# A change to a kernel

A Trainium2 kernel in Tile for eight cores. Each change is traced through the code before it is run; then its result is given, and at the end why.

## The inputs

From the reference program:

~~~python
kernel_name = 'mk_sandwich_d1_jaxref_r8_477394'
~~~

The reference program's inputs, by name, type and shape, before any split over the cores:

~~~text
L0_attn_x: bfloat16 [1, 2048, 256]
L0_attn_w_qkv: bfloat16 [256, 768]
L0_attn_w_o: bfloat16 [256, 256]
L0_ffn_ln_w: bfloat16 [256]
L0_ffn_ff_ln_w: bfloat16 [256]
L0_ffn_wq: bfloat16 [256, 2048]
L0_ffn_wk: bfloat16 [256, 512]
L0_ffn_wv: bfloat16 [256, 512]
L0_ffn_wo: bfloat16 [2048, 256]
L0_ffn_gate_w: bfloat16 [256, 8]
L0_ffn_w1: bfloat16 [8, 256, 896]
L0_ffn_w3: bfloat16 [8, 256, 896]
L0_ffn_w2: bfloat16 [8, 896, 256]
~~~

## The kernel

This version passes the check below.

~~~python
import numpy as np
from contextlib import ExitStack
import concourse.bass as bass
import concourse.tile as tile
from concourse import mybir, masks
FP = mybir.dt.float32
BF = mybir.dt.bfloat16
HF = mybir.dt.float16
I32 = mybir.dt.int32
AF = mybir.ActivationFunctionType
OP = mybir.AluOpType
AX = mybir.AxisListType
GROUPS = [list(range(8))]
L1_SHIFT = -2.0
L1_MEAN, L1_HI = 2.0 ** -12, 1e9
L2_SHIFT = (-20.0, -65.0, -80.0)
L2_LO, L2_HI = 1e-30, 1e35
EPS = 1e-5
NR = 4
def input_shard_spec():
    return {}
def _tables():
    pos = (8 * np.arange(256)[None, :] + np.arange(8)[:, None]).astype(np.float32)
    inv1 = (1.0 / 10000.0 ** (np.arange(0, 16, 2, dtype=np.float32) / 16)).astype(np.float32)
    f1 = inv1[(np.arange(128) % 16) % 8]
    a1 = (pos[:, None, :] * f1[None, :, None]).astype(np.float32)
    t1 = np.stack([np.cos(a1), np.sin(a1)], axis=2)
    inv2 = (1000000.0 ** (-np.arange(0, 128, 2, dtype=np.float32) / 128)).astype(np.float32)
    f2 = inv2[np.arange(128) % 64]
    a2 = (pos[:, None, :] * f2[None, :, None]).astype(np.float32)
    sg = np.where(np.arange(128) < 64, 1.0, -1.0).astype(np.float32)[None, :, None]
    t2 = np.stack([np.cos(a2), np.sin(a2) * sg], axis=2)
    r = np.arange(128) // 16
    ik = np.arange(128) % 16
    m = np.zeros((8, 128, 4, 16), np.float32)
    for c in range(8):
        iq = np.arange(16)[None, :]
        ok = (ik[:, None] < iq) | ((ik[:, None] == iq) & (r[:, None] <= c))
        m[c] = np.where(ok, 0.0, -60000.0)[:, None, :]
    hm = (np.arange(128)[:, None] // 16 == np.arange(8)[None, :]).astype(np.float32)
    kg = (128 * np.arange(4)[:, None, None] + np.arange(8)[None, :, None] + 8 * np.arange(16)[None, None, :]).reshape(-1)
    kg = np.broadcast_to(kg, (128, 512))
    qg = (8 * (np.arange(128)[None, :, None, None] + 128 * np.arange(2)[None, None, :, None])
          + np.arange(8)[:, None, None, None] - 512 * np.arange(4)[None, None, None, :]).reshape(8, 128, 8)
    c_ = np.ascontiguousarray
    return (c_(t1.reshape(8, 128, 512).astype(np.float32)), c_(t2.reshape(8, 128, 512).astype(np.float16)),
            c_(m.astype(np.float16)), c_(hm), c_(kg.astype(np.float16)), c_(qg.astype(np.float32)))
def kernel(tc, ins, outs):
    nc = tc.nc
    out = outs[0]
    t1, t2, mk, hm, kg, qg = _tables()
    t1d = nc.inline_tensor(t1, name="rope1_tab")
    t2d = nc.inline_tensor(t2, name="rope2_tab")
    mkd = nc.inline_tensor(mk, name="mask_tab")
    hmd = nc.inline_tensor(hm, name="hm_tab")
    kgd = nc.inline_tensor(kg, name="key_tab")
    qgd = nc.inline_tensor(qg, name="query_tab")
    with ExitStack() as st:
        const = st.enter_context(tc.tile_pool(name="const", bufs=1))
        work = st.enter_context(tc.tile_pool(name="work", bufs=2))
        wpool = st.enter_context(tc.tile_pool(name="wts", bufs=NR))
        dram = st.enter_context(tc.tile_pool(name="dram", bufs=1, space=bass.MemoryType.DRAM))
        psS = st.enter_context(tc.tile_pool(name="psS", bufs=4, space=bass.MemoryType.PSUM))
        psG = st.enter_context(tc.tile_pool(name="psG", bufs=2, space=bass.MemoryType.PSUM))
        psA = st.enter_context(tc.tile_pool(name="psA", bufs=1, space=bass.MemoryType.PSUM))
        TAG = dict(K1r0="kr", K1r1="kr1", wo2="kr", K1h0="kh0", K2h1="kh0",
                   qx0="qx0", qx1="qx1", QT1="qx0", wqkv="QT0", wrot="wv2", rt1="wk2")
        def kt_(shape, dt, name):
            return const.tile(shape, dt, name=name, tag=TAG.get(name, name))
        def pS(shape, dt=FP, name="s"):
            return psS.tile(shape, dt, name=name, tag="S")
        def pG(shape, dt=FP, name="g"):
            return psG.tile(shape, dt, name=name, tag="G")
        K1r = [kt_([128, 8, 256], HF, f"K1r{t}") for t in range(2)]
        K2r = [kt_([128, 8, 512], HF, f"K2r{t}") for t in range(2)]
        V1h = [kt_([128, 8, 272], HF, f"V1h{t}") for t in range(2)]
        V2h = [kt_([128, 8, 512], HF, f"V2h{t}") for t in range(2)]
        oall = [dram.tile([128, 8, 256], BF, name=f"oall{t}") for t in range(2)]
        fgr = const.tile([128, 8, 2], HF, name="fgr")
        opened = ExitStack()
        cc = opened.enter_context(tc.collective(
            replica_groups=GROUPS, sems=11,
            shared_outs=[x[:] for x in K1r + K2r + V1h + V2h + oall + [fgr]]))
        sems = list(cc.sems)
        inc = {}
        def bcast(i, dst, src, pattern):
            inc[i] = cc.remote_dma_broadcast_einops(dst, src, remote_sem=sems[i], repeat=pattern,
                                                     sizes={"k": 8} if "k" in pattern else None)
        def arrive(i, dst):
            cc.wait_inc(sems[i], inc[i], acquire=[dst])
        pid = nc.sync.partition_id()
        xo = kt_([128, 2, 256], BF, "xo")
        xv = ins["L0_attn_x"][0, :, :].rearrange("(t p c) d -> p t (c d)", p=128, c=8)
        nc.sync.dma_start(out=xo[:], in_=xv[:, :, bass.ds(pid * 256, 256)])
        wqkv = kt_([128, 2, 768], BF, "wqkv")
        nc.scalar.dma_start(out=wqkv[:], in_=ins["L0_attn_w_qkv"][:, :].rearrange("(k p) n -> p k n", p=128))
        rt1 = kt_([128, 2, 256], FP, "rt1")
        nc.sync.dma_start(out=rt1[:], in_=t1d[bass.ds(pid, 1), :, :].rearrange("o p (a i) -> p (o a) i", a=2))
        hmt = kt_([128, 8], FP, "hmt")
        nc.scalar.dma_start(out=hmt[:], in_=hmd[:, :])
        hmh = kt_([128, 8], HF, "hmh")
        nc.vector.tensor_copy(hmh[:], hmt[:])
        mask = kt_([128, 4, 16], HF, "mask")
        nc.sync.dma_start(out=mask[:], in_=mkd[bass.ds(pid, 1), :, :, :].rearrange("o p a i -> p (o a) i"))
        qgt = kt_([128, 8], FP, "qgt")
        nc.sync.dma_start(out=qgt[:], in_=qgd[bass.ds(pid, 1), :, :].rearrange("o p a -> p (o a)"))
        ident = kt_([128, 128], HF, "ident")
        masks.make_identity(nc, ident[:])
        identf = kt_([128, 128], FP, "identf")
        masks.make_identity(nc, identf[:])
        ones = kt_([128, 1], BF, "ones")
        nc.vector.memset(ones[:], 1.0)
        mhalf = kt_([128, 2], FP, "mhalf")
        nc.gpsimd.memset(mhalf[:], -0.5)
        thr = kt_([128, 2], FP, "thr")
        nc.gpsimd.tensor_scalar(thr[:], qgt[:].rearrange("p (t c) -> p t c", c=4)[:, :, 0], 1.0, L1_MEAN, OP.add, OP.mult)
        def bn(src, mv):
            s6 = work.tile([128, 6], FP, name="s6")
            nc.vector.bn_stats(out=s6[:], in_=src)
            nc.vector.bn_aggr(out=mv, in_=s6[:])
        def pow_half(dst, src, n):
            nc.gpsimd.tensor_tensor(dst, src, mhalf[:, 0:n], OP.pow)
        def rsqrt(var_ap, nm):
            t = work.tile([128, 1], FP, name="rv")
            nc.vector.tensor_scalar(t[:], var_ap, EPS, None, OP.add)
            r = work.tile([128, 1], FP, name=f"rs_{nm}")
            pow_half(r[:], t[:], 1)
            return r
        def transpose2(src, dst, pool, scale=None):
            p = pool([128, 2, 128], HF, "tp")
            for k in range(2):
                nc.tensor.transpose(p[:, k, :], src[:, k * 128:(k + 1) * 128], ident[:])
            if scale is None:
                nc.vector.tensor_copy(dst[:], p[:])
            else:
                for k in range(2):
                    nc.vector.tensor_scalar(dst[:, k, :], p[:, k, :], scale[:, k:k + 1], None, OP.mult)
        wrot = kt_([128, 2, 512], BF, "wrot")
        w4 = wqkv[:, :, 0:512].rearrange("p k (h two j) -> p k h two j", two=2, j=8)
        r4 = wrot[:].rearrange("p k (h two j) -> p k h two j", two=2, j=8)
        for k in range(2):
            nc.vector.tensor_scalar(r4[:, k, :, 0, :], w4[:, k, :, 1, :], -1.0, None, OP.mult)
            nc.gpsimd.tensor_copy(r4[:, k, :, 1, :], w4[:, k, :, 0, :])
        xnT = []
        for t in range(2):
            mv = work.tile([128, 2], FP, name="mva")
            bn(xo[:, t, :], mv[:])
            r = rsqrt(mv[:, 1:2], "a")
            xn = work.tile([128, 256], HF, name="xn")
            nc.vector.tensor_scalar(xn[:], xo[:, t, :], mv[:, 0:1], r[:], OP.subtract, OP.mult)
            xt = kt_([128, 2, 128], HF, f"xnT{t}")
            transpose2(xn, xt, pS)
            xnT.append(xt)
        def proj1(t, col0, dst):
            pp = pS([128, 2, 2, 128], FP, "pp")
            for (i, w) in enumerate((wqkv, wrot)):
                for m in range(2):
                    for k in range(2):
                        nc.tensor.matmul(pp[:, i, m, :], lhsT=w[:, k, col0 + m * 128: col0 + (m + 1) * 128],
                                         rhs=xnT[t][:, k, :], start=(k == 0), stop=(k == 1))
            a = work.tile([128, 2, 128], HF, name="ra1")
            b = work.tile([128, 2, 128], HF, name="rb1")
            ts = slice(t * 128, (t + 1) * 128)
            nc.vector.tensor_tensor(a[:], pp[:, 0, :, :], rt1[:, 0:1, ts].to_broadcast([128, 2, 128]), OP.mult)
            nc.vector.tensor_tensor(b[:], pp[:, 1, :, :], rt1[:, 1:2, ts].to_broadcast([128, 2, 128]), OP.mult)
            nc.vector.tensor_tensor(dst, a[:], b[:], OP.add)
        kT1, vaugs = [], []
        VPAT = "R (k i) f -> S (R i) k f"
        for t in range(2):
            vaug = kt_([128, 16, 17], HF, f"vaug{t}")
            nc.gpsimd.memset(vaug[:, :, 16:17], 1.0)
            kT = kt_([128, 256], HF, f"kT1{t}")
            kT1.append(kT)
            proj1(t, 256, kT[:].rearrange("p (m i) -> p m i", m=2))
            bcast(t, K1r[t][:], kT[:], "R p f -> S p R f")
            pv = pS([128, 256], FP, "pv")
            for k in range(2):
                nc.tensor.matmul(pv[:], lhsT=xnT[t][:, k, :], rhs=wqkv[:, k, 512:768], start=(k == 0), stop=(k == 1))
            nc.scalar.copy(vaug[:, :, 0:16], pv[:].rearrange("p (h d) -> p h d", d=16))
            vaugs.append(vaug)
            bcast(2 + t, V1h[t][:], vaug[:].rearrange("p h c -> p (h c)"), VPAT)
        wu = pG([128, 512], FP, "wu")
        for i in range(10):
            nc.tensor.matmul(wu[:], lhsT=xnT[1][:, 0, :], rhs=wrot[:, 0, :], start=True, stop=True)
        qT1 = [kt_([128, 2, 128], HF, f"qT1{t}") for t in range(2)]
        qx = [kt_([128, 2, 8, 128], HF, f"qx{t}") for t in range(2)]
        for t in range(2):
            proj1(t, 0, qT1[t][:])
            for m in range(2):
                nc.vector.tensor_tensor(qx[t][:, m, :, :], qT1[t][:, m:m + 1, :].to_broadcast([128, 8, 128]),
                                        hmh[:].unsqueeze(2).to_broadcast([128, 8, 128]), OP.mult)
        K1h = []
        for t in range(2):
            K1 = kt_([128, 2, 8, 8, 16], HF, f"K1h{t}")
            arrive(t, K1r[t][:])
            for m in range(2):
                nc.vector.tensor_copy(K1[:, m, :, :, :].rearrange("p k r i -> p r k i"),
                                      K1r[t][:, :, m * 128:(m + 1) * 128].rearrange("p r (k i) -> p r k i", i=16))
            K1h.append(K1)
            arrive(2 + t, V1h[t][:])
        def wload(d, i):
            nc.sync.dma_start(out=d, in_=i)
        wo1 = kt_([128, 2, 256], BF, "wo1")
        wload(wo1[:], ins["L0_attn_w_o"][:, :].rearrange("(k p) n -> p k n", p=128))
        rt2 = kt_([128, 2, 256], HF, "rt2")
        wload(rt2[:], t2d[bass.ds(pid, 1), :, :].rearrange("o p (a i) -> p (o a) i", a=2))
        lnw = kt_([128, 2], BF, "lnw")
        ffw = kt_([128, 2], BF, "ffw")
        with nc.allow_non_contiguous_dma(reason="tiny"):
            wload(lnw[:], ins["L0_ffn_ln_w"][:].rearrange("(k p) -> p k", p=128))
            wload(ffw[:], ins["L0_ffn_ff_ln_w"][:].rearrange("(k p) -> p k", p=128))
        wk2 = kt_([128, 2, 512], BF, "wk2")
        wq2 = kt_([128, 2, 2048], BF, "wq2")
        for (dst, key, n) in ((wk2, "L0_ffn_wk", 1), (wq2, "L0_ffn_wq", 4)):
            for c in range(n):
                sg_ = work.tile([128, 2, 512], BF, name="wstage")
                wload(sg_[:], ins[key][:, c * 512:(c + 1) * 512].rearrange("(k p) n -> p k n", p=128))
                for k in range(2):
                    nc.gpsimd.tensor_copy(
                        dst[:, k, c * 512:(c + 1) * 512].rearrange("p (h two j) -> p h two j", two=2, j=64),
                        sg_[:, k, :].rearrange("p (h j two) -> p h two j", two=2, j=64))
        wv2 = kt_([128, 2, 512], BF, "wv2")
        wload(wv2[:], ins["L0_ffn_wv"][:, :].rearrange("(k p) n -> p k n", p=128))
        gw = kt_([128, 2, 8], BF, "gw")
        wload(gw[:], ins["L0_ffn_gate_w"][:, :].rearrange("(k p) n -> p k n", p=128))
        lnf = kt_([128, 2], FP, "lnf")
        nc.vector.tensor_copy(lnf[:], lnw[:])
        fff = kt_([128, 2], FP, "fff")
        nc.vector.tensor_copy(fff[:], ffw[:])
        gwf = kt_([128, 2, 8], FP, "gwf")
        nc.vector.tensor_copy(gwf[:], gw[:])
        wo2 = kt_([128, 16, 256], BF, "wo2")
        wload(wo2[:], ins["L0_ffn_wo"][:, :].rearrange("(k p) n -> p k n", p=128))
        W = {}
        def load_expert(e):
            ab = wpool.tile([128, 2, 2, 896], BF, name="w13")
            c = wpool.tile([128, 7, 256], BF, name="w2")
            wload(ab[:, 0, :, :], ins["L0_ffn_w1"][e, :, :].rearrange("(k p) n -> p k n", p=128))
            wload(ab[:, 1, :, :], ins["L0_ffn_w3"][e, :, :].rearrange("(k p) n -> p k n", p=128))
            wload(c[:], ins["L0_ffn_w2"][e, :, :].rearrange("(k p) n -> p k n", p=128))
            W[e] = (ab[:, 0, :, :], ab[:, 1, :, :], c)
        Ss, Ps = {}, {}
        def pipeline(n, qk, ex, av, ahead=3, lag=1):
            for i in range(min(ahead, n)):
                qk(i)
            for i in range(n):
                ex(i)
                if i + ahead < n:
                    qk(i + ahead)
                if i >= lag:
                    av(i - lag)
            for i in range(max(0, n - lag), n):
                av(i)
        def q_lo(t, kt):
            return max(0, 16 * kt - 128 * t)
        NP = 10
        Pring = [kt_([128, 4, 128], HF, f"P{i}") for i in range(NP)]
        zeros = [0] * NP
        pc = [0]
        def new_p(q0, zero_on=None):
            i = pc[0] % NP
            pc[0] += 1
            if zero_on is not None and zeros[i] < q0:
                zero_on.memset(Pring[i][:, :, zeros[i]:q0], 0.0)
                zeros[i] = q0
            zeros[i] = min(zeros[i], q0)
            return Pring[i][:]
        def att1(t):
            O = psA.tile([128, 16, 17], FP, name="o1", tag="acc")
            chunks = [(kt, hc) for kt in range(8 * (t + 1)) for hc in range(4)]
            last = 8 * (t + 1) - 1
            def qk(n):
                kt, hc = chunks[n]
                m, q0, h0 = hc // 2, q_lo(t, kt), (hc % 2) * 4
                S = pS([128, 4, 128], FP, "S1")
                diag = kt >= 8 * t
                nc.tensor.matmul(S[:, :, q0:128], lhsT=K1h[kt // 8][:, m, kt % 8, :, :].rearrange("p r i -> p (r i)"),
                                 rhs=qx[t][:, m, h0:h0 + 4, q0:128], start=True, stop=not diag, skip_group_check=True)
                if diag:
                    nc.tensor.matmul(S[:, :, q0:q0 + 16], lhsT=ident[:], rhs=mask[:], start=False, stop=True,
                                     skip_group_check=True)
                Ss[n] = S
            def ex(n):
                kt, hc = chunks[n]
                q0 = q_lo(t, kt)
                P = new_p(q0, nc.gpsimd if t else nc.vector)
                nc.scalar.activation(P[:, :, q0:128], Ss.pop(n)[:, :, q0:128], AF.Exp, scale=0.25, bias=L1_SHIFT)
                Ps[n] = P
            def av(n):
                kt, hc = chunks[n]
                P = Ps.pop(n)
                for hh in range(4):
                    h = hc * 4 + hh
                    nc.tensor.matmul(O[:, h, :], lhsT=P[:, hh, :], rhs=V1h[kt // 8][:, kt % 8, h * 17:(h + 1) * 17],
                                     start=(kt == 0 and h == 0), stop=(kt == last and h == 15), skip_group_check=True)
            pipeline(len(chunks), qk, ex, av)
            return O
        kgt = kt_([128, 512], HF, "kgt")
        def safe_rows(lhsT, kchunk, scale, qg4, av, l_out):
            def scores(c):
                S = pS([128, 512], FP, "Sx")
                nc.tensor.matmul(S[:], lhsT=lhsT, rhs=kchunk(c), start=True, stop=True)
                sm = work.tile([128, 512], FP, name="sm", bufs=1)
                nc.vector.tensor_scalar(sm[:], kgt[:], qg4[:, c:c + 1], -1e30, OP.is_gt, OP.mult)
                nc.vector.tensor_tensor(sm[:], sm[:], S[:], OP.add)
                return sm
            mx = work.tile([128, 4], FP, name="mx")
            for c in range(4):
                nc.vector.reduce_max(out=mx[:, c:c + 1], in_=scores(c)[:], axis=AX.X)
            nm = work.tile([128, 1], FP, name="nm")
            nc.vector.reduce_max(out=nm[:], in_=mx[:], axis=AX.X)
            nc.vector.tensor_scalar(nm[:], nm[:], -scale, None, OP.mult)
            l4 = work.tile([128, 4], FP, name="l4")
            for c in range(4):
                P = Pring[2 * c][:].rearrange("p h q -> p (h q)")
                nc.scalar.activation(P, scores(c)[:], AF.Exp, scale=scale, bias=nm[:], accum_out=l4[:, c:c + 1])
                pt = pS([128, 4, 128], HF, "ptx")
                for kt in range(4):
                    nc.tensor.transpose(pt[:, kt, :], P[:, kt * 128:(kt + 1) * 128], ident[:])
                PT = Pring[2 * c + 1][:]
                nc.vector.tensor_copy(PT, pt[:])
                for kt in range(4):
                    av(c * 4 + kt, PT[:, kt, :])
            nc.vector.reduce_sum(out=l_out, in_=l4[:], axis=AX.X)
        O1 = att1(0)
        x1 = kt_([128, 2, 256], FP, "x1")
        xp = kt_([128, 2, 256], FP, "xp")
        mvc = kt_([128, 2, 2], FP, "mvc")
        off = kt_([128, 2], FP, "off")
        rr = kt_([128, 2, 2], FP, "rr")
        okl = kt_([128, 2, 32], FP, "okl")
        K2h = [None, None]
        QT = [None, None]
        hTs = [None, None]
        def init_xp(t):
            nc.vector.tensor_scalar(xp[:, t, :], x1[:, t, :], mvc[:, t, 0:1], rr[:, t, 0:1], OP.subtract, OP.mult)
        def rope4(dst, w, h0, hT, t, on_act, add=None):
            p = pG([128, 4, 128], FP, "pq")
            for j in range(4):
                for k in range(2):
                    nc.tensor.matmul(p[:, j, :], lhsT=w[:, k, (h0 + j) * 128:(h0 + j + 1) * 128], rhs=hT[:, k, :],
                                     start=(k == 0), stop=(k == 1))
            src = p
            if on_act:
                src = work.tile([128, 4, 128], HF, name="rp")
                nc.scalar.copy(src[:], p[:])
            a = work.tile([128, 4, 128], HF, name="ra")
            b = work.tile([128, 4, 128], HF, name="rb")
            ts = slice(t * 128, (t + 1) * 128)
            nc.vector.tensor_tensor(a[:], src[:], rt2[:, 0:1, ts].to_broadcast([128, 4, 128]), OP.mult)
            for (lo, hi) in ((0, 64), (64, 0)):
                (nc.vector if lo == 0 or not on_act else add or nc.vector).tensor_tensor(b[lo:lo + 64, :, :], src[hi:hi + 64, :, :],
                                        rt2[hi:hi + 64, 1:2, ts].to_broadcast([64, 4, 128]), OP.mult)
            (add or nc.vector).tensor_tensor(dst, a[:], b[:], OP.add)
        def chain(t, O, on_act, safe=None):
            if safe is not None:
                at = safe
            else:
                l = O[:, :, 16]
                ge = work.tile([128, 16], FP, name="ge1")
                nc.vector.tensor_scalar(ge[:], l, thr[:, t:t + 1], None, OP.is_ge)
                nc.vector.scalar_tensor_tensor(okl[:, t, 16:32], l, L1_HI, ge[:], OP.is_le, OP.mult)
                rl = work.tile([128, 16], FP, name="rl1")
                nc.vector.reciprocal(rl[:], l)
                at = work.tile([128, 256], HF, name="at")
                nc.vector.tensor_tensor(at[:].rearrange("p (h d) -> p h d", d=16), O[:, :, 0:16],
                                        rl[:].unsqueeze(2).to_broadcast([128, 16, 16]), OP.mult)
            atT = work.tile([128, 2, 128], HF, name="atT")
            transpose2(at, atT, pG)
            po = pG([128, 256], FP, "po")
            for k in range(2):
                nc.tensor.matmul(po[:], lhsT=atT[:, k, :], rhs=wo1[:, k, :], start=(k == 0), stop=(k == 1))
            mvb = work.tile([128, 2], FP, name="mvb")
            bn(po[:], mvb[:])
            r = rsqrt(mvb[:, 1:2], "b")
            nc.vector.scalar_tensor_tensor(x1[:, t, :], po[:], r[:], xo[:, t, :], OP.mult, OP.add)
            nc.gpsimd.tensor_tensor(off[:, t:t + 1], mvb[:, 0:1], r[:], OP.mult)
            bn(x1[:, t, :], mvc[:, t, :])
            v2_ = work.tile([128, 2], FP, name="v2_")
            nc.vector.tensor_scalar(v2_[:, 1:2], mvc[:, t, 1:2], 1.0 + EPS, EPS * EPS, OP.mult, OP.add)
            nc.vector.tensor_scalar(v2_[:, 0:1], mvc[:, t, 1:2], EPS, None, OP.add)
            pow_half(rr[:, t, :], v2_[:], 2)
            hb = work.tile([128, 256], HF, name="hb")
            nc.vector.tensor_scalar(hb[:], x1[:, t, :], mvc[:, t, 0:1], rr[:, t, 1:2], OP.subtract, OP.mult)
            hT = kt_([128, 2, 128], HF, f"hT{t}")
            transpose2(hb, hT, pG, scale=lnf)
            kT2 = kt_([128, 4, 128], HF, f"kT2{t}")
            rope4(kT2[:], wk2, 0, hT, t, on_act)
            if safe is None:
                bcast(4 + t, K2r[t][:], kT2[:].rearrange("p g i -> p (g i)"), "R p f -> S p R f")
            pv2 = pG([128, 512], FP, "pv2")
            for k in range(2):
                nc.tensor.matmul(pv2[:], lhsT=hT[:, k, :], rhs=wv2[:, k, :], start=(k == 0), stop=(k == 1))
            v2 = kt_([128, 512], HF, f"v2{t}")
            if on_act:
                nc.scalar.copy(v2[:], pv2[:])
            else:
                nc.vector.tensor_copy(v2[:], pv2[:])
            if safe is None:
                bcast(6 + t, V2h[t][:], v2[:], VPAT)
            else:
                safe_kv2(t, kT2, v2)
            init_xp(t)
            QT[t] = kt_([128, 16, 128], HF, f"QT{t}")
            hTs[t] = hT
        def rope_q(t, g, on_act, add=None):
            rope4(QT[t][:, 4 * g:4 * g + 4, :], wq2, 4 * g, hTs[t], t, on_act, add)
        def load_kv2(t):
            K2 = kt_([128, 4, 8, 8, 16], HF, f"K2h{t}")
            arrive(4 + t, K2r[t][:])
            for g in range(4):
                o, i = (K2[:, g, :, :, :].rearrange("p k r i -> p r k i"),
                        K2r[t][:, :, g * 128:(g + 1) * 128].rearrange("p r (k i) -> p r k i", i=16))
                (nc.vector.tensor_copy, nc.scalar.copy, nc.gpsimd.tensor_copy, nc.gpsimd.tensor_copy)[g](o, i)
            arrive(6 + t, V2h[t][:])
            K2h[t] = K2
        scale2 = 1.0 / float(np.sqrt(128.0))
        def wo_add(t, g, OT, rl):
            for j in range(2):
                pw = pS([128, 2, 256], FP, "pw")
                for h in range(2):
                    nc.tensor.matmul(pw[:, h, :], lhsT=OT[:, 2 * j + h, :], rhs=wo2[:, 4 * g + 2 * j + h, :],
                                     start=True, stop=True)
                for h in range(2):
                    nc.vector.scalar_tensor_tensor(xp[:, t, :], pw[:, h, :], rl[:, 2 * j + h:2 * j + h + 1],
                                                   xp[:, t, :], OP.mult, OP.add)
        def att2(t):
            nk = 8 * (t + 1)
            pool_kt = (2, 4, 7, 9, 12)
            acc, O2 = {}, {}
            def qk(n):
                g, kt = divmod(n, nk)
                q0 = q_lo(t, kt)
                S = pS([128, 4, 128], FP, "S2")
                diag = kt >= 8 * t
                nc.tensor.matmul(S[:, :, q0:128], lhsT=K2h[kt // 8][:, g, kt % 8, :, :].rearrange("p r i -> p (r i)"),
                                 rhs=QT[t][:, 4 * g:4 * g + 4, q0:128], start=True, stop=not diag,
                                 skip_group_check=True)
                if diag:
                    nc.tensor.matmul(S[:, :, q0:q0 + 16], lhsT=ident[:], rhs=mask[:], start=False, stop=True,
                                     skip_group_check=True)
                Ss[n] = S
            def ex(n):
                g, kt = divmod(n, nk)
                q0 = q_lo(t, kt)
                P = new_p(q0, None if t else nc.gpsimd).bitcast(BF)
                S = Ss.pop(n)
                cuts = [(0, 16, 0), (16, 128, 1)] if t == 0 and kt == 0 else [(q0, 128, t + 1)]
                for (a0, a1, i) in cuts:
                    nc.scalar.activation(P[:, :, a0:a1], S[:, :, a0:a1], AF.Exp, scale=scale2, bias=L2_SHIFT[i])
                Ps[n] = P
                if t == 0:
                    return
                if kt == 0:
                    acc[g] = [work.tile([128, 4, 128], BF, name="aL"), None, P]
                a = acc[g]
                if kt == 1:
                    nc.vector.tensor_tensor(a[0][:, :, q0:128], a[2][:, :, q0:128], P[:, :, q0:128], OP.add)
                    if q0:
                        nc.vector.tensor_copy(a[0][:, :, 0:q0], a[2][:, :, 0:q0])
                elif kt in pool_kt:
                    if kt == pool_kt[0]:
                        a[2] = P
                    elif kt == pool_kt[1]:
                        a[1] = work.tile([128, 4, 128], BF, name="aP")
                        qp = q_lo(t, pool_kt[0])
                        if qp:
                            nc.gpsimd.memset(a[1][:, :, 0:qp], 0.0)
                            nc.gpsimd.tensor_copy(a[1][:, :, qp:q0], a[2][:, :, qp:q0])
                        nc.gpsimd.tensor_tensor(a[1][:, :, q0:128], a[2][:, :, q0:128], P[:, :, q0:128], OP.add)
                    else:
                        nc.gpsimd.tensor_tensor(a[1][:, :, q0:128], a[1][:, :, q0:128], P[:, :, q0:128], OP.add)
                elif kt > 1:
                    nc.vector.tensor_tensor(a[0][:, :, q0:128], a[0][:, :, q0:128], P[:, :, q0:128], OP.add)
            def av(n):
                g, kt = divmod(n, nk)
                q0 = q_lo(t, kt)
                if kt == 0:
                    O2[g] = psA.tile([128, 4, 128], FP, name="o2", tag="acc")
                    if t == 0:
                        acc[g] = psA.tile([128, 4], FP, name="l2", tag="y")
                P = Ps.pop(n)
                if t == 0:
                    for h in range(4):
                        nc.tensor.matmul(acc[g][:, h:h + 1], lhsT=P[:, h, :], rhs=ones[:], start=(kt == 0 and h == 0),
                                         stop=(kt == nk - 1 and h == 3), skip_group_check=True)
                nc.tensor.matmul(O2[g][:, :, q0:128], lhsT=V2h[kt // 8][:, kt % 8, g * 128:(g + 1) * 128],
                                 rhs=P[:, :, q0:128], start=(kt == 0), stop=(kt == nk - 1), skip_group_check=True)
                if kt < nk - 1:
                    return
                OT = work.tile([128, 4, 128], BF, name="OT")
                nc.scalar.copy(OT[:], O2[g][:])
                if t == 0:
                    pl = acc[g]
                else:
                    pl = pS([128, 4], FP, "pl")
                    for h in range(4):
                        for i in range(2):
                            nc.tensor.matmul(pl[:, h:h + 1], lhsT=acc[g][i][:, h, :], rhs=ones[:], start=(i == 0),
                                             stop=(i == 1))
                rl = work.tile([128, 4], FP, name="rl2")
                nc.vector.reciprocal(rl[:], pl[:])
                ge = work.tile([128, 4], FP, name="ge")
                nc.vector.tensor_scalar(ge[:], pl[:], L2_LO, None, OP.is_ge)
                nc.vector.scalar_tensor_tensor(okl[:, t, 4 * g:4 * g + 4], pl[:], L2_HI, ge[:], OP.is_le, OP.mult)
                wo_add(t, g, OT, rl)
            pipeline(4 * nk, qk, ex, av)
        htb = [None, None]
        we = kt_([128, 2, 8], FP, "we")
        weh = kt_([128, 2, 8], FP, "weh")
        def route(t, pool):
            mve = work.tile([128, 2], FP, name="mve")
            bn(xp[:, t, :], mve[:])
            ms = work.tile([128, 1], FP, name="ms2")
            nc.vector.scalar_tensor_tensor(ms[:], mve[:, 0:1], mve[:, 0:1], mve[:, 1:2], OP.mult, OP.add)
            r = rsqrt(ms[:], "e")
            hn = work.tile([128, 256], FP, name="hn", bufs=1)
            nc.vector.tensor_scalar(hn[:], xp[:, t, :], r[:], None, OP.mult)
            p = pool([128, 2, 128], FP, "tpf")
            for k in range(2):
                nc.tensor.transpose(p[:, k, :], hn[:, k * 128:(k + 1) * 128], identf[:])
            hb_ = kt_([128, 2, 128], BF, f"htb{t}")
            htf = work.tile([128, 2, 128], FP, name="htf", bufs=1)
            for k in range(2):
                nc.scalar.activation(hb_[:, k, :], p[:, k, :], AF.Copy, scale=fff[:, k:k + 1])
                nc.vector.tensor_scalar(htf[:, k, :], p[:, k, :], fff[:, k:k + 1], None, OP.mult)
            htb[t] = hb_
            pg = pool([128, 8], FP, "pg")
            for k in range(2):
                nc.tensor.matmul(pg[:], lhsT=htf[:, k, :], rhs=gwf[:, k, :], start=(k == 0), stop=(k == 1))
            lg = work.tile([128, 8], FP, name="lg")
            nc.vector.tensor_copy(lg[:], pg[:])
            top = work.tile([128, 8], FP, name="top")
            nc.vector.max(out=top[:], in_=lg[:])
            th = work.tile([128, 1], FP, name="th")
            nc.vector.tensor_tensor(th[:], top[:, 0:1], top[:, 1:2], OP.subtract)
            nc.scalar.activation(th[:], th[:], AF.Tanh, scale=0.5)
            g2 = work.tile([128, 1], FP, name="g2")
            nc.vector.tensor_scalar(g2[:], th[:], -0.5, 0.5, OP.mult, OP.add)
            s1 = work.tile([128, 8], FP, name="s1")
            nc.vector.tensor_scalar(s1[:], lg[:], top[:, 0:1], th[:], OP.is_ge, OP.mult)
            s2 = work.tile([128, 8], FP, name="s2")
            nc.vector.tensor_scalar(s2[:], lg[:], top[:, 1:2], g2[:], OP.is_ge, OP.mult)
            nc.vector.tensor_tensor(we[:, t, :], s1[:], s2[:], OP.add)
            nc.vector.tensor_scalar(weh[:, t, :], we[:, t, :], 0.5, None, OP.mult)
        def moe(t, order, pool, ahead, silu, nxt):
            fch = [(i, e, f0, min(2, 7 - f0)) for i, e in enumerate(order) for f0 in (0, 2, 4, 6)]
            Y = {}
            def gu(n):
                i, e, f0, nf = fch[n]
                p = pool([128, 2, 2, 128], FP, "gu")
                for a in range(2):
                    for f in range(nf):
                        for k in range(2):
                            nc.tensor.matmul(p[:, a, f, :], lhsT=W[e][a][:, k, (f0 + f) * 128:(f0 + f + 1) * 128],
                                             rhs=htb[t][:, k, :], start=(k == 0), stop=(k == 1))
                Ss[n] = p
            def act(n):
                i, e, f0, nf = fch[n]
                p = Ss.pop(n)
                sg = work.tile([128, 2, 128], BF, name="sg", bufs=2)
                if silu:
                    nc.scalar.activation(sg[:, 0:nf, :], p[:, 0, 0:nf, :], AF.Silu)
                else:
                    th = work.tile([128, 2, 128], FP, name="tg", bufs=2)
                    nc.scalar.activation(th[:, 0:nf, :], p[:, 0, 0:nf, :], AF.Tanh, scale=0.5)
                    nc.vector.scalar_tensor_tensor(sg[:, 0:nf, :], th[:, 0:nf, :], 1.0, p[:, 0, 0:nf, :],
                                                   OP.add, OP.mult)
                ac = work.tile([128, 2, 128], BF, name="ac", bufs=3)
                nc.vector.tensor_tensor(ac[:, 0:nf, :], p[:, 1, 0:nf, :], sg[:, 0:nf, :], OP.mult)
                Ps[n] = ac
            def down(n):
                i, e, f0, nf = fch[n]
                if f0 == 0:
                    Y[e] = psA.tile([128, 256], FP, name="ye", tag="y")
                ac = Ps.pop(n)
                for f in range(nf):
                    nc.tensor.matmul(Y[e][:], lhsT=ac[:, f, :], rhs=W[e][2][:, f0 + f, :],
                                     start=(f0 + f == 0), stop=(f0 + f == 6))
                if f0 == 6:
                    nc.vector.scalar_tensor_tensor(xp[:, t, :], Y[e][:], (we if silu else weh)[:, t, e:e + 1], xp[:, t, :],
                                                   OP.mult, OP.add)
                    nxt(i)
            pipeline(len(fch), gu, act, down, ahead=ahead)
        ob = kt_([128, 2, 256], BF, "ob")
        def final_ln(t):
            mvf = work.tile([128, 2], FP, name="mvf")
            bn(xp[:, t, :], mvf[:])
            r = rsqrt(mvf[:, 1:2], "f")
            yf = work.tile([128, 256], FP, name="yf", tag="y1")
            nc.vector.scalar_tensor_tensor(yf[:], xp[:, t, :], r[:], x1[:, t, :], OP.mult, OP.add)
            b = work.tile([128, 1], FP, name="fb")
            nc.vector.scalar_tensor_tensor(b[:], mvf[:, 0:1], r[:], off[:, t:t + 1], OP.mult, OP.add)
            nc.vector.tensor_scalar(ob[:, t, :], yf[:], b[:], None, OP.subtract)
        chain(0, O1, False)
        for g in range(4):
            rope_q(0, g, False)
        O1 = att1(1)
        load_kv2(0)
        chain(1, O1, True)
        load_kv2(1)
        for e in range(NR):
            load_expert(e)
        att2(0)
        rope_q(1, 0, True)
        route(0, pG)
        for g in range(1, 4):
            rope_q(1, g, True, nc.gpsimd)
        att2(1)
        okm = work.tile([128, 1], FP, name="okm")
        nc.vector.tensor_reduce(out=okm[:], in_=okl[:].rearrange("p t h -> p (t h)"), axis=AX.X, op=OP.min)
        fg = kt_([128, 2], HF, "fg")
        nc.vector.tensor_copy(fg[:], okm[:].to_broadcast([128, 2]))
        bcast(10, fgr[:], fg[:], "R p f -> S p R f")
        nl = 8 - NR
        order1 = list(range(nl, 8)) + list(range(nl))
        ne = 3
        moe(0, list(range(ne)), pG, 2, False, lambda i: load_expert(NR + i) if i < nl else None)
        route(1, pG)
        moe(0, list(range(ne, 8)), pS, 3, True, lambda i: load_expert(NR + ne + i) if ne + i < nl else None)
        final_ln(0)
        bcast(8, oall[0][:], ob[:, 0, :], "R p f -> S p R f")
        def store(t, eng):
            eng.dma_start(out=out[0, t * 1024:(t + 1) * 1024, :].rearrange("(p c) d -> p c d", c=8), in_=oall[t][:])
        arrive(8, oall[0][:])
        store(0, nc.gpsimd)
        moe(1, order1, pS, 3, True, lambda i: load_expert(i) if i < nl else None)
        final_ln(1)
        bcast(9, oall[1][:], ob[:, 1, :], "R p f -> S p R f")
        arrive(10, fgr[:])
        okb = work.tile([128, 1], BF, name="okb")
        nc.vector.tensor_reduce(out=okb[:], in_=fgr[:].rearrange("p r f -> p (r f)"), axis=AX.X, op=OP.min)
        pk = pG([1, 1], FP, "pk")
        nc.tensor.matmul(pk[:], lhsT=okb[:], rhs=ones[:], start=True, stop=True)
        ok = kt_([1, 1], I32, "ok")
        nc.vector.tensor_scalar(ok[:], pk[:], 127.5, None, OP.is_ge)
        arrive(9, oall[1][:])
        store(1, nc.sync)
        opened.close()
        def gather(dst, src, pattern="R p f -> S p R f"):
            with tc.collective(replica_groups=GROUPS, sems=1, shared_outs=[dst]) as c:
                n = c.remote_dma_broadcast_einops(dst, src, remote_sem=c.sems[0], repeat=pattern,
                                                   sizes={"k": 8} if "k" in pattern else None)
                c.wait_inc(c.sems[0], n, acquire=[dst])
        kall = dram.tile([128, 8, 512], HF, name="kall")
        kall1 = dram.tile([128, 8, 256], HF, name="kall1")
        def safe_kv2(t, kT2, v2):
            gather(kall[:], kT2[:].rearrange("p g i -> p (g i)"))
            gather(V2h[t][:], v2[:], VPAT)
            K2 = kt_([128, 4, 8, 8, 16], HF, f"K2h{t}")
            for g in range(4):
                for kt in range(8):
                    c0 = g * 128 + kt * 16
                    nc.sync.dma_start(out=K2[:, g, kt, :, :], in_=kall[:, :, c0:c0 + 16])
            K2h[t] = K2
        okv = nc.values_load(ok[0:1, 0:1], min_val=0, max_val=1)
        with tc.If(okv < 1):
            nc.sync.dma_start(out=kgt[:], in_=kgd[:, :])
            K1h = []
            for t in range(2):
                gather(kall1[:], kT1[t][:])
                gather(V1h[t][:], vaugs[t][:].rearrange("p h c -> p (h c)"), VPAT)
                K1 = kt_([128, 2, 8, 8, 16], HF, f"K1h{t}")
                for m in range(2):
                    for kt in range(8):
                        c0 = m * 128 + kt * 16
                        nc.sync.dma_start(out=K1[:, m, kt, :, :], in_=kall1[:, :, c0:c0 + 16])
                K1h.append(K1)
            ats = []
            for t in range(2):
                q = kt_([128, 2, 8, 128], HF, "qx1")
                for m in range(2):
                    for h in range(8):
                        nc.vector.tensor_scalar(q[:, m, h, :], qT1[t][:, m, :], hmt[:, h:h + 1], None, OP.mult)
                at = work.tile([128, 256], HF, name="at")
                with tc.For_i(0, 2) as m, tc.For_i(0, 8) as h8:
                    v1x = work.tile([128, 16, 16], HF, name="v1x", bufs=1)
                    k1x = const.tile([128, 2048], HF, name="k1x", tag="QT0")
                    for hf in range(2):
                        nc.vector.tensor_copy(v1x[:, hf * 8:(hf + 1) * 8, :],
                                              V1h[hf][:, :, bass.ds(h8 * 17 + m * 136, 16)])
                        nc.vector.tensor_copy(k1x[:, hf * 1024:(hf + 1) * 1024],
                                              K1h[hf][:].rearrange("p m k r i -> p (m k r i)")[:, bass.ds(m * 1024, 1024)])
                    ob_ = psA.tile([128, 16], FP, name="osx", tag="y")
                    q1 = work.tile([128, 128], HF, name="q1x", bufs=1)
                    nc.vector.tensor_copy(q1[:], q[:].rearrange("p m h q -> p (m h q)")[:, bass.ds(m * 1024 + h8 * 128, 128)])
                    def avx(kt, PT, ob_=ob_):
                        nc.tensor.matmul(ob_[:], lhsT=PT, rhs=v1x[:, kt, :], start=(kt == 0), stop=(kt == 15))
                    lx = work.tile([128, 1], FP, name="lx")
                    safe_rows(q1[:], lambda c: k1x[:, c * 512:(c + 1) * 512], 0.25, qgt[:, 4 * t:4 * t + 4], avx, lx[:])
                    nc.vector.reciprocal(lx[:], lx[:])
                    nc.vector.tensor_scalar(at[:, bass.ds(m * 128 + h8 * 16, 16)], ob_[:], lx[:], None, OP.mult)
                ats.append(at)
            for t in range(2):
                chain(t, None, False, ats[t])
                for g in range(4):
                    rope_q(t, g, False)
            for t in range(2):
                for g in range(4):
                    lx = work.tile([128, 4], FP, name="lx2")
                    OT = work.tile([128, 4, 128], BF, name="OT")
                    for j in range(4):
                        ob_ = psA.tile([128, 128], FP, name="osx", tag="y")
                        def avx(kt, PT, ob_=ob_, g=g):
                            nc.tensor.matmul(ob_[:], lhsT=V2h[kt // 8][:, kt % 8, g * 128:(g + 1) * 128], rhs=PT,
                                             start=(kt == 0), stop=(kt == 15))
                        def kch(c, g=g):
                            return K2h[c // 2][:, g, :, :, :].rearrange("p k r i -> p (k r i)")[
                                :, (c % 2) * 512:(c % 2 + 1) * 512]
                        safe_rows(QT[t][:, 4 * g + j, :], kch, scale2, qgt[:, 4 * t:4 * t + 4], avx, lx[:, j:j + 1])
                        nc.vector.tensor_copy(OT[:, j, :], ob_[:])
                    rl = work.tile([128, 4], FP, name="rl2")
                    nc.vector.reciprocal(rl[:], lx[:])
                    wo_add(t, g, OT, rl)
                route(t, pS)
            for e in range(NR):
                load_expert(e)
            moe(0, list(range(8)), pS, 3, True, lambda i: load_expert(NR + i) if i < nl else None)
            moe(1, order1, pS, 3, True, lambda i: load_expert(i) if i < nl else None)
            for t in range(2):
                final_ln(t)
                gather(oall[t][:], ob[:, t, :])
                store(t, nc.sync)
~~~

## The check

Each version is built for the chip and then run in the instruction-level simulator with its race detector on. The run must end, and the outputs must be finite and agree with the reference within bounds. A version can fail by a data race, a semaphore race, a deadlock, NaN or inf, wrong values, a read of memory that it has not written, or a refusal by the build. The simulator fills memory that was never written with NaN and refuses most reads of bytes that still belong to an earlier tile. Tile gives a tile its slot at its first write; tiles of one tag take their slots in the order in which the code first writes them, while other ready work may be reordered; a deadlock over slots is found when the kernel is built.

## Change 1, to the kernel above

~~~diff
--- before.py
+++ after.py
@@ -98,8 +98,8 @@
         nc.sync.dma_start(out=rt1[:], in_=t1d[bass.ds(pid, 1), :, :].rearrange("o p (a i) -> p (o a) i", a=2))
         hmt = kt_([128, 8], FP, "hmt")
         nc.scalar.dma_start(out=hmt[:], in_=hmd[:, :])
-        hmh = kt_([128, 8], HF, "hmh")
-        nc.vector.tensor_copy(hmh[:], hmt[:])
+        parity = kt_([128, 2], FP, "parity")
+        nc.vector.tensor_reduce(out=parity[:], in_=hmt[:].rearrange("p (j two) -> p two j", two=2), axis=AX.X, op=OP.add)
         mask = kt_([128, 4, 16], HF, "mask")
         nc.sync.dma_start(out=mask[:], in_=mkd[bass.ds(pid, 1), :, :, :].rearrange("o p a i -> p (o a) i"))
         qgt = kt_([128, 8], FP, "qgt")
@@ -183,12 +183,11 @@
         for i in range(10):
             nc.tensor.matmul(wu[:], lhsT=xnT[1][:, 0, :], rhs=wrot[:, 0, :], start=True, stop=True)
         qT1 = [kt_([128, 2, 128], HF, f"qT1{t}") for t in range(2)]
-        qx = [kt_([128, 2, 8, 128], HF, f"qx{t}") for t in range(2)]
+        qx = [kt_([128, 2, 2, 128], HF, f"qx{t}") for t in range(2)]
         for t in range(2):
             proj1(t, 0, qT1[t][:])
-            for m in range(2):
-                nc.vector.tensor_tensor(qx[t][:, m, :, :], qT1[t][:, m:m + 1, :].to_broadcast([128, 8, 128]),
-                                        hmh[:].unsqueeze(2).to_broadcast([128, 8, 128]), OP.mult)
+            for par in range(2):
+                nc.vector.tensor_scalar(qx[t][:, :, par, :], qT1[t][:], parity[:, par:par + 1], None, OP.mult)
         K1h = []
         for t in range(2):
             K1 = kt_([128, 2, 8, 8, 16], HF, f"K1h{t}")
@@ -274,8 +273,12 @@
                 m, q0, h0 = hc // 2, q_lo(t, kt), (hc % 2) * 4
                 S = pS([128, 4, 128], FP, "S1")
                 diag = kt >= 8 * t
-                nc.tensor.matmul(S[:, :, q0:128], lhsT=K1h[kt // 8][:, m, kt % 8, :, :].rearrange("p r i -> p (r i)"),
-                                 rhs=qx[t][:, m, h0:h0 + 4, q0:128], start=True, stop=not diag, skip_group_check=True)
+                for j in range(2):
+                    rows = slice(16 * h0 + 32 * j, 16 * h0 + 32 * j + 32)
+                    nc.tensor.matmul(S[:, 2 * j:2 * j + 2, q0:128],
+                                     lhsT=K1h[kt // 8][rows, m, kt % 8, :, :].rearrange("p r i -> p (r i)"),
+                                     rhs=qx[t][rows, m, :, q0:128], start=(j == 0), stop=(j == 1 and not diag),
+                                     skip_group_check=True)
                 if diag:
                     nc.tensor.matmul(S[:, :, q0:q0 + 16], lhsT=ident[:], rhs=mask[:], start=False, stop=True,
                                      skip_group_check=True)
@@ -349,7 +352,7 @@
             ts = slice(t * 128, (t + 1) * 128)
             nc.vector.tensor_tensor(a[:], src[:], rt2[:, 0:1, ts].to_broadcast([128, 4, 128]), OP.mult)
             for (lo, hi) in ((0, 64), (64, 0)):
-                (nc.vector if lo == 0 or not on_act else add or nc.vector).tensor_tensor(b[lo:lo + 64, :, :], src[hi:hi + 64, :, :],
+                nc.vector.tensor_tensor(b[lo:lo + 64, :, :], src[hi:hi + 64, :, :],
                                         rt2[hi:hi + 64, 1:2, ts].to_broadcast([64, 4, 128]), OP.mult)
             (add or nc.vector).tensor_tensor(dst, a[:], b[:], OP.add)
         def chain(t, O, on_act, safe=None):
@@ -411,7 +414,7 @@
             for g in range(4):
                 o, i = (K2[:, g, :, :, :].rearrange("p k r i -> p r k i"),
                         K2r[t][:, :, g * 128:(g + 1) * 128].rearrange("p r (k i) -> p r k i", i=16))
-                (nc.vector.tensor_copy, nc.scalar.copy, nc.gpsimd.tensor_copy, nc.gpsimd.tensor_copy)[g](o, i)
+                (nc.scalar.copy if t and g > 1 else nc.vector.tensor_copy)(o, i)
             arrive(6 + t, V2h[t][:])
             K2h[t] = K2
         scale2 = 1.0 / float(np.sqrt(128.0))
@@ -601,11 +604,11 @@
         load_kv2(1)
         for e in range(NR):
             load_expert(e)
+        rope_q(1, 0, True)
         att2(0)
-        rope_q(1, 0, True)
+        for g in range(1, 4):
+            rope_q(1, g, True)
         route(0, pG)
-        for g in range(1, 4):
-            rope_q(1, g, True, nc.gpsimd)
         att2(1)
         okm = work.tile([128, 1], FP, name="okm")
         nc.vector.tensor_reduce(out=okm[:], in_=okl[:].rearrange("p t h -> p (t h)"), axis=AX.X, op=OP.min)
@@ -668,7 +671,7 @@
                 K1h.append(K1)
             ats = []
             for t in range(2):
-                q = kt_([128, 2, 8, 128], HF, "qx1")
+                q = const.tile([128, 2, 8, 128], HF, name="qxs", tag="QT1s")
                 for m in range(2):
                     for h in range(8):
                         nc.vector.tensor_scalar(q[:, m, h, :], qT1[t][:, m, :], hmt[:, h:h + 1], None, OP.mult)
~~~

### Trace

1. Hunks in order.
 - `hmh` (HF, [128,8]) goes. `parity` (FP, [128,2]) comes from a reduce of `hmt`.
 - `qx` shrinks from [128,2,8,128] to [128,2,2,128] (tags qx0, qx1) and is filled by two `tensor_scalar` per t.
 - `att1.qk` replaces one 128-row matmul by two of 32 rows into one `S` tile (psS).
 - `rope4` puts both half products on `nc.vector`.
 - `load_kv2` puts its copies on vector, or on scalar for t=1, g>1.
 - `rope_q(1, 0)` moves ahead of `att2(0)`. The other three move ahead of `route(0)` and lose gpsimd.
 - The safe path's `q` takes a new tag, QT1s.

2. `parity`: `"p (j two) -> p two j"` makes [128,2,4], and the reduce over X sums `hmt[p, 2j+two]`. For p=0 the set column is 0, so the result is (1,0). For p=17 it is column 1, giving (0,1). For p=112 it is column 7, giving (0,1). The output is fp32 with exact small integers, written on VectorE after the `hmt` load. Is `hmh` still read anywhere? Its only reader was the replaced multiply, and the safe path uses `hmt`. Nothing dangles.

3. `qx`: `qx[t][:, :, par, :]` is [128,2,128], matching `qT1[t][:]`. The scalar is an fp32 [128,1] column. Par 0 and 1 together fill all 2·2·128 elements, so no byte stays unwritten before `att1` reads. The operands are legal for VectorE.

4. Arithmetic of the split scores, n=0: kt=0, hc=0, m=0, h0=0, q0=0. j=0 takes rows 0..32, heads 0 and 1; par=0 keeps rows 0..15 and par=1 keeps 16..31, so `S[:, 0:2]` holds heads 0 and 1. j=1 takes rows 32..64 and gives heads 2 and 3 in `S[:, 2:4]`. For hc=1, h0=4, the rows are 64..96 and 96..128, heads 4 to 7. For hc=3, m=1, the same rows serve heads 12 to 15. For t=1, kt=15, q0=112, columns 112..128 alone are written, and `ex` reads only those. The scores are numerically the same as before.

5. Flags: j=0 has `start=True`, which clears the written-bits of the whole 2 KiB bank over all four quadrants (the output has 128 partitions). j=1 has `start=False` and addresses disjoint columns whose bits are now clear, so it overwrites. The mask matmul, `start=False`, then adds to all four heads. If the matmuls ran one after another, the sums would be right.

6. Do they run one after another? j=0 has lhsT and rhs starting at partition 16·h0, and j=1 at 16·h0+32, each with 32 contraction rows. The Trainium skill's tensor engine page says that the row tile follows from the operands' start partition, and that matmuls in distinct row groups run concurrently, about 4 ns apart. So for hc=0 the tiles are row groups 0 and 1; for hc=1 they are 2 and 3. Both write 128 output partitions, all four quadrants.

7. Which bank do both write? `S = pS([128, 4, 128], FP, "S1")` is 4·128·4 = 2048 bytes, exactly one bank. Head slots 0:2 are its first KiB and 2:4 its second. So two TensorE writes from different row tiles land in one bank and the same quadrants, in disjoint columns. The skill's PSUM page says different row tiles may not access one bank at the same time, that software must keep them apart, and that the collision was measured for two such writes.

8. Does anything order them? No instruction on another engine sits between j=0 and j=1; the loop issues them back to back. Both are TensorE instructions, so any dependency between them gives queue order only, and this pattern is the stated exception where the framework's bank tracking is not enough. Completion in program order does not separate their streaming: at q0=0 each has 2·128 = 256 columns, roughly 107 ns even at full clock, against a 4 ns start gap. On the last trip, kt=15, each has 2·16 = 32 columns, still above one write. The overlap therefore occurs from n=0, in all 32 chunks of `att1(0)` and 64 of `att1(1)`. No line closes this.

9. Mask matmul: `lhsT=ident[:]` uses all 128 rows, so it shares row groups with both predecessors. Its neighbour j=1 occupies one of those groups. This adds no plainer fault than step 8.

10. `rope4`: for (0,64) the inputs `src[64:]` and `rt2[64:]` start in the same quadrant, and for (64,0) both start at 0. On VectorE the two SBUF inputs never start in different quadrants. Legal, also with `src` in PSUM, since only one input is then from PSUM.

11. `load_kv2`: all four g ranges are still written for each t. Copies follow `arrive(4 + t, ...)` through `K2r`. Could vector waiting on K2r0 block a peer? Each core broadcasts K2r0 in `chain(0)`, before its own `load_kv2(0)`, so there is no cycle. K2r1 is likewise sent in `chain(1)` before its copies.

12. Moved `rope_q(1, ...)`: QT1 sits on tag qx0, whose earlier tile `qx0` is last read in `att1(0)`. `rope_q(1, 0)` comes after `chain(1)`, which sets `hTs[1]` and `QT[1]`. It needs pG, rp, ra and rb, each freed by its own consumers without `att2(0)`. All four groups precede `att2(1)`. No slot cycle appears.

13. Space: tag qx1 falls from 4096 to 1024 bytes, QT1s adds 4096, qx0 stays 4096 through QT1, so the net growth is 1024. Bytes before the change: const 130464, wts 4·(7168+3584) = 43008, work about 36096, total 209568. After: 210592 against about 208 KiB. It fits. The safe path's second `q` on QT1s waits for the first's readers in the loops, which come earlier.

14. Weighing: values, flags, slots and space hold. The fault is steps 6 to 8: row tiles 16·h0 and 16·h0+32 write one S bank with nothing but issue order between them. It is met on the first `qk` of `att1(0)` and on every schedule. The forecast is that the race detector reports a PSUM bank conflict there. The remaining doubt is whether the simulator models concurrency between row tiles; if it does not, the version would pass.

Verdict before the run: it fails with a data race (chance of passing: 25 in 100).

### Result

The version failed with a data race.

~~~text
concourse.bass_interp.WorkerRaceCondition: Worker process crashed during simulation: 2 (exit code 1), 3 (exit code 1), 7 (exit code 1), 8 (exit code 1)
Worker 2 raised bass_rust.PsumBankConflict: PSUM bank conflict (core 1): PE WRITE(S1_352) and the earlier PE WRITE(S1_352) both use PSUM bank 0, partitions 0-31, and nothing orders them: the earlier instruction is PE instruction #102 and engine PE is only synchronized with PE instructions through #100. PSUM collision: two Tensor Engine matmuls from different row tiles (stationary operands at SBUF partitions 0 and 32, tiling mode 32x128) write the same PSUM bank quadrant (partitions 0-127 and 0-127) without ordering. The PE array runs different row tiles of one tiling mode concurrently; on trn2 [cut]
Prior Instruction I-353 :  PE Matmult out=[dt.float32@S1_352_set:[[512, 128], [1, 256]]] in=[dt.float16@qx0_254_set:[[512, 32], [1, 256]], dt.float16@K1h0_288_set:[[2048, 32], [1, 128]]] start_tensor_calc=True stop_tensor_calc=False tile_size=(32, 128) tile_position=(0, 0) ldweights=False  layer=timed_kernel
Current Instruction I-354 :  PE Matmult out=[dt.float32@S1_352_set+256:[[512, 128], [1, 256]]] in=[dt.float16@qx0_254_set+16384:[[512, 32], [1, 256]], dt.float16@K1h0_288_set+65536:[[2048, 32], [1, 128]]] start_tensor_calc=False stop_tensor_calc=False tile_size=(32, 128) tile_position=(32, 0) ldweights=False  update:S[PE_88]+=2 layer=timed_kernel
Prior Instruction Traceback:
File "kernel.py", line 328, in kernel
O1 = att1(0)
File "kernel.py", line 299, in att1
pipeline(len(chunks), qk, ex, av)
File "kernel.py", line 244, in pipeline
qk(i)
File "kernel.py", line 278, in qk
nc.tensor.matmul(S[:, 2 * j:2 * j + 2, q0:128],
Current 
~~~

## Trying a fix

Steps 6 to 8 found it: I-353 and I-354, stationary operands at partitions 0 and 32, both write `S1_352` in PSUM bank 0. Ordering PE #102 before the second write, or one row tile for the 32-row products of a bank, would cure it; regrouping heads gives the latter without another bank.

~~~diff
--- before.py
+++ after.py
@@ -271,12 +271,12 @@
             def qk(n):
                 kt, hc = chunks[n]
-                m, q0, h0 = hc // 2, q_lo(t, kt), (hc % 2) * 4
+                q0 = q_lo(t, kt)
+                rows = slice(32 * hc, 32 * hc + 32)
                 S = pS([128, 4, 128], FP, "S1")
                 diag = kt >= 8 * t
-                for j in range(2):
-                    rows = slice(16 * h0 + 32 * j, 16 * h0 + 32 * j + 32)
-                    nc.tensor.matmul(S[:, 2 * j:2 * j + 2, q0:128],
+                for m in range(2):
+                    nc.tensor.matmul(S[:, 2 * m:2 * m + 2, q0:128],
                                      lhsT=K1h[kt // 8][rows, m, kt % 8, :, :].rearrange("p r i -> p (r i)"),
-                                     rhs=qx[t][rows, m, :, q0:128], start=(j == 0), stop=(j == 1 and not diag),
+                                     rhs=qx[t][rows, m, :, q0:128], start=(m == 0), stop=(m == 1 and not diag),
                                      skip_group_check=True)
                 if diag:
@@ -294,5 +294,5 @@
                 P = Ps.pop(n)
                 for hh in range(4):
-                    h = hc * 4 + hh
+                    h = 8 * (hh // 2) + 2 * hc + hh % 2
                     nc.tensor.matmul(O[:, h, :], lhsT=P[:, hh, :], rhs=V1h[kt // 8][:, kt % 8, h * 17:(h + 1) * 17],
                                      start=(kt == 0 and h == 0), stop=(kt == last and h == 15), skip_group_check=True)
~~~

Each `S` now receives its two 32-row products from one row tile, `32 * hc`, so queue order suffices. Its slots hold heads 2hc, 2hc+1, 2hc+8 and 2hc+9, and `av` follows that map; heads 0 and 15 stay first and last for the flags. Slot counts and space do not move. The remaining risk is the 128-row mask matmul into the same bank: the message speaks only of row tiles of one tiling mode, so it likely passes. Chance of passing: 84 in 100.

The patched version passed the check.

The patched version passed, which confirms the regrouped heads and the `av` map, and the checker accepted the 128-row mask matmul in the same bank; it was not run on a chip. The patch cures the fault: both products of an `S` tile come from row tile `32 * hc`. It gives up only the overlap of row groups within one tile; the compact `qx` and the 32-row products stay. The printed code shows no other place to mend.

## Why change 1 failed

The rule comes from the Trainium skill's PSUM page: TensorE writes from different row tiles of one tiling mode into one bank × quadrant need an order beyond issue order, and disjoint columns do not supply it. Before the change, one 128-row matmul made all the scores of an `S` tile, so no second row tile wrote the bank.

A chip would be harmed (not run): that page measured error 1004 for this pattern from 4 fp32 columns per matmul, and these have 256 at q0=0.

The trace in hindsight. Steps 6 to 8 decided it, and they hold. Recounted: 256 columns, 32 and 64 chunks, and the space sum 130464 + 43008 + 36096 = 209568, plus 1024 = 210592.

The failing run settles the doubt in step 14: the checker does model row tiles running concurrently. It also shows that the version built, so the fit in step 13 and the absence of a slot deadlock in step 12 held. Steps 10 to 12 concern code after the crash. The patched version leaves that code as the change made it, and its pass bears those steps out for the path that was run; nothing printed shows that the safe path was taken. The pass also agrees with step 9, where the mask matmul adds no fault of its own.

To carry over. When matmuls of one tiling mode contract over fewer than 128 partitions, for instance after a full-height matmul is split into row slices, check whether two of them from different row tiles write the same PSUM bank quadrant with only TensorE queue order between them; disjoint columns do not protect.
